# A change to a kernel

A Trainium2 kernel in raw Bass. Each change is traced through the code before it is run; then its result is given, and at the end why.

## The inputs

From the reference program:

~~~python
kernel_name = 'mk_flamingo_gated_d1_seqx_r4_4faa87'
~~~

The reference program's inputs, by name, type and shape:

~~~text
x: float32 [8, 512, 256]
ctx_1024: float32 [8, 512, 256]
g_xattn: float32 [1]
g_ffn: float32 [1]
L0_xattn_wq: float32 [256, 256]
L0_xattn_bq: float32 [256]
L0_xattn_wk: float32 [256, 256]
L0_xattn_bk: float32 [256]
L0_xattn_wv: float32 [256, 256]
L0_xattn_bv: float32 [256]
L0_xattn_wo: float32 [256, 256]
L0_xattn_bo: float32 [256]
L0_xattn_pos_bias: float32 [512, 512]
L0_xattn_gamma: float32 [256]
L0_xattn_beta: float32 [256]
L0_xattn_w1: float32 [256, 1024]
L0_xattn_b1: float32 [1024]
L0_xattn_w2: float32 [1024, 256]
L0_xattn_b2: float32 [256]
L0_ffn_W_r: float32 [256, 256]
L0_ffn_W_k: float32 [256, 256]
L0_ffn_W_v: float32 [256, 256]
L0_ffn_mu_r: float32 [256]
L0_ffn_mu_k: float32 [256]
~~~

## The kernel

This version passes the check below. Parts that the changes do not touch are left out, as marked.

~~~python
from contextlib import ExitStack
import concourse.bass as bass
from concourse import mybir
F32 = mybir.dt.float32
F32R = mybir.dt.float32r
ALU = mybir.AluOpType
ACT = mybir.ActivationFunctionType
AX_X = mybir.AxisListType.X
P = 128
BATCH = 8
T = 512
D = 256
# ... lines 13 to 15 left out
TT = T // P
DC = D // P
# ... lines 18 to 27 left out
FIRST_MID = 1
FIRST_EMB = 3
NU = 8
C_BQ, C_BK, C_GAMMA, C_BETA, C_MUR, C_MUK, C_B1 = range(0, 7 * DC, DC)
# ... lines 32 to 38 left out
def flamingo_gated_block(nc, A_x, A_ctx, A_vec, A_rows, A_far, A_pos, A_wk, A_wq, A_wv, A_wo,
                         A_w1, A_w2, A_fk, A_fr, A_fv, out):
    ctx = ExitStack()
    with ctx:
        def sb(name, cols, dt=F32):
            return ctx.enter_context(nc.sbuf_tensor(name, [P, cols], dt))[:, :]
        def sem(name):
            return ctx.enter_context(nc.semaphore(name))
        ident = sb("ident", P)
# ... lines 48 to 53 stand in the diff
        beta_t = sb("beta_t", D)
        bo_rows = sb("bo_rows", D)
        gamma_rows = sb("gamma_rows", D)
# ... lines 57 to 90 left out
        x1 = sb("x1", TT * D)
        xn_t = sb("xn_t", DC * (T + 1))
        x_in = sb("x_in", TT * D)
        xk = sb("xk", DC * T)
        xk_hi, xk_lo = sb("xk_hi", DC * T, F32R), sb("xk_lo", DC * T, F32R)
        xr = sb("xr", DC * T)
        far_in = xr[:, 0:2 * TT * FAR]
        xr_hi, xr_lo = hid_hi[0], hid_lo[0]
        out_sb = sb("out_sb", TT * D)
# ... lines 100 to 112 left out
        def bank(pair, b=0, n=512):
            o = pair * PAIR + 512 * b
            return ps[:, o:o + n]
        def pair(k):
            return ps[:, k * PAIR:(k + 1) * PAIR]
        x_landed, ctx_landed, again_landed, out_stored = (sem("x_landed"), sem("ctx_landed"), sem("again_landed"),
                                                             sem("out_stored"))
        vec_landed, rows_landed, far_landed = sem("vec_landed"), sem("rows_landed"), sem("far_landed")
# ... lines 121 to 127 left out
        ident_set, const_set, dve_const, act_const = sem("ident_set"), sem("const_set"), sem("dve_const"), sem("act_const")
# ... lines 129 to 138 left out
        norm_done = {k: sem(f"norm_{k}_done") for k in ("head", "mid", "fin")}
        emb_bo_done, ff_sum_done = sem("emb_bo_done"), sem("ff_sum_done")
        a_scaled_done, a_rows_done = sem("a_scaled_done"), sem("a_rows_done")
        emb_done, emb_turned, emb_hi_done, emb_lo_done = (sem("emb_done"), sem("emb_turned"), sem("emb_hi_done"),
                                                          sem("emb_lo_done"))
# ... lines 144 to 154 left out
        beta_w1_done, b1_done = sem("beta_w1_done"), sem("b1_done")
        w1_done, hid_shifted, neg_b1_done = sem("w1_done"), sem("hid_shifted"), sem("neg_b1_done")
        hid_hi_done, hid_lo_done, w2_done, ff_half_done = (sem("hid_hi_done"), sem("hid_lo_done"), sem("w2_done"),
# ... lines 158 to 164 stand in the diff
        relu_k_done, sq_done, sq_hi_done, sq_lo_done, tanh_r_done = (sem("relu_k_done"), sem("sq_done"), sem("sq_hi_done"),
                                                                   sem("sq_lo_done"), sem("tanh_r_done"))
        gated_done, out_done = sem("gated_done"), sem("out_done")
        ek_landed, sums_landed, mid_landed, emb_landed, fin_landed = (sem("ek_landed"), sem("sums_landed"), sem("mid_landed"),
                                                                      sem("emb_landed"), sem("fin_landed"))
        room_filled = sem("room_filled")
        key_room, sum_room, mid_room, emb_room, fin_room = (
            nc.dram_tensor(f"{k}_room", [P * n], F32, kind="Internal").ap()
            for k, n in (("key", PAIR), ("sum", DC * SQ), ("mid", PAIR), ("emb", PAIR), ("fin", PAIR)))
        last_norm_dve, last_sq_lo = sem("last_norm_dve"), sem("last_sq_lo")
        def after(eng, s, count):
            if not isinstance(count, int) or count > 0:
                eng.wait_ge(s, count)
        def most(count, top):
            return min(count, top) if isinstance(count, int) else count
        def has(n):
            return not isinstance(n, int) or 0 <= n < BATCH
        def f32(ap):
            return ap.bitcast(F32)
        def tile(ap, a, n=D):
            return ap[:, a * n:(a + 1) * n]
        def low(eng, dst, src, hi, ready, count, done):
            eng.wait_ge(ready, count)
            eng.tensor_tensor(dst, src, f32(hi), ALU.subtract).then_inc(done, 1)
        def xk_low(eng, n):
            low(eng, xk_lo, xk, xk_hi, xk_hi_done, DC * (n + 1), xk_lo_done)
# ... lines 191 to 202 left out
        fin_blocks, fin_square = xk, out_sb
        def by_squares(ap):
            return ap.rearrange("p (a x j) -> p x a j", a=NB, j=SQ)
        def by_columns(ap):
            return ap.rearrange("p (x a j) -> p x a j", a=NB, j=SQ)
# ... lines 208 to 215 left out
        def fin_moved(n):
            return 16 * NB * (n + 1)
# ... lines 218 to 222 left out
        def mid_stored(n):
            return 16 * (STORES * (n - FIRST_MID) + (1 if n == FIRST_MID else 3))
# ... lines 225 to 228 left out
        def mid_squares(n):
            return FIRST_MID <= n < BATCH - 1
# ... lines 231 to 240 left out
        def ek_low(eng, n):
            low(eng, by_columns(ek_lo), by_squares(ek_square), by_columns(ek_hi), ek_hi_done, n + 1, ek_lo_done)
        def emb_square_low(eng, n):
            low(eng, by_columns(emb_lo), by_squares(emb_square), by_columns(emb_hi), emb_hi_done, n + 1, emb_lo_done)
        def a_square_low(eng, n):
            low(eng, by_columns(a_lo), by_squares(mid_square), by_columns(a_hi), a_hi_done, DC * (n + 1), a_lo_done)
        sum_slots = ek_rows.rearrange("p (c k r) -> p c k r", c=DC, k=3)[:, :, :, 0:TT]
        sum_copies = ek_sums.rearrange("p (c k j) -> p c k j", c=DC, k=1).to_broadcast([P, DC, 3, TT])
        def make_emb(eng, n, p):
            eng.wait_ge(ctx_landed, 16 * (n + 1))
            eng.wait_ge(norm_done["head"], TT * (n + 1))
# ... lines 252 to 266 stand in the diff
            return hid[q % 2], hid_hi[q % 2], hid_lo[q % 2]
        def hid_free(eng, n, q):
            if is_last(n) and q >= 2:
                eng.wait_ge(*((v_done, BATCH) if q == 2 else (wo_done, BATCH)))
            else:
                after(eng, w2_done, NQ * n + q - 1)
        def relu_pair(n, q):
            if is_last(n):
# ... lines 275 to 282 left out
        def chunk(ap, h, c):
            return half(ap, h)[:, D * c:D * (c + 1)]
        def xn_half(h, shift):
# ... lines 286 to 292 stand in the diff
            for n in range(1, BATCH):
                step(n, n % 2)
        def ew_window(j):
# ... lines 296 to 303 left out
        def load_unit(eng, u):
            dst = stage[UNIT_STAGE[u]]
            if u in SQUARES:
                for k, a in enumerate(SQUARES[u]):
                    eng.dma_start(dst[:, 512 * k:512 * (k + 1)].rearrange("p (c n) -> p c n", c=DC),
                                  a.rearrange("(c p) n -> p c n", p=P)).then_inc(unit_landed[u], 16)
            elif u < 4:
                eng.dma_start(dst, A_w1[(u - 2) * P:(u - 1) * P, :]).then_inc(unit_landed[u], 16)
            else:
                eng.dma_start(dst.rearrange("p (c n) -> p c n", c=4),
# ... lines 314 to 318 left out
        def _(sp):
# ... lines 320 to 331 left out
            def store(n):
                sp.wait_ge(out_done, n + 1)
                sp.dma_start(rows_of(out, n), out_sb.rearrange("p (b a d) -> p b a d", b=1, a=TT)).then_inc(out_stored, 16)
# ... lines 335 to 367 left out
            def load_emb(n):
# ... lines 369 to 372 left out
                else:
                    sp.wait_ge(gated_done, n - 3)
# ... lines 375 to 436 left out
        def _(pool):
            def stats(kind, n):
# ... lines 439 to 441 left out
                pool.tensor_tensor(ve[kind], mvs[:, 1], eps_col, ALU.add).then_inc(ve_done[kind], 1)
                if kind != "ff":
                    pool.tensor_tensor(nm[kind], mvs[:, 0], minus_one, ALU.mult).then_inc(ve_done[kind], 1)
# ... lines 445 to 450 left out
                if kind != "ff":
                    pool.wait_ge(rs_done[kind], n + 1)
                    pool.tensor_tensor(nmr[kind], nm[kind], rs[kind], ALU.mult).then_inc(nmr_done[kind], 1)
            def with_row(dst, src, row, op, done):
                r = row.rearrange("p (o d) -> p o d", o=1).to_broadcast([P, TT, D])
                pool.tensor_tensor(dst.rearrange("p (a d) -> p a d", a=TT), src.rearrange("p (a d) -> p a d", a=TT), r, op
                                   ).then_inc(done, 1)
# ... lines 458 to 467 left out
            def unit_low(u):
                pool.wait_ge(w_hi_done, u + 1)
                pool.tensor_tensor(w_lo[u], stage[UNIT_STAGE[u]], f32(w_hi[u]), ALU.subtract).then_inc(w_lo_done[u], 1)
# ... lines 471 to 474 left out
            def x_plus_beta(n):
                pool.wait_ge(dve_const, 3)
                pool.wait_ge(again_landed, 16 * (n + 1))
                add_row(x_beta, beta_t, x_beta_done)
# ... lines 479 to 500 left out
            for a in range(TT):
                v = tile(far_in, TT + a, FAR)
                pool.tensor_scalar(v, v, c_col[:, a:a + 1], None, ALU.mult).then_inc(far_masked, 1)
# ... lines 504 to 507 left out
            low(pool, emb_lo, xk, emb_hi, emb_raw_done, 1, emb_lo_done)
# ... lines 509 to 515 left out
            pool.wait_ge(dve_const, 4)
            def step(i, p):
                a, b, d, e = i - 2, i - 1, i + 1, i + 2
                if has(a):
                    pool.wait_ge(norm_done["fin"], TT * (a + 1))
                ev_low(i)
                if has(d) and d >= FIRST_EMB:
                    emb_square_low(pool, d)
                finish_a(b, 1 - p)
# ... lines 525 to 532 stand in the diff
                y_low(pool, i)
                if i == FIRST_MID:
                    stats("mid", i)
                    scale_a(i, p)
                if has(e):
# ... lines 538 to 544 stand in the diff
                    stats("mid", i)
                if has(e):
                    pool.wait_ge(norm_done["mid"], TT * (i + 1))
# ... lines 548 to 553 stand in the diff
                if has(d):
                    pool.wait_ge(x1_done, TT * (b + 1))
                    ek_low(pool, d)
                stats("fin", b)
            run_steps(pool, step)
            def last_stats(kind, h):
# ... lines 560 to 563 left out
                pool.tensor_tensor(ve[kind][:, cols], mvs[:, 1][:, cols], eps_col[:, cols], ALU.add).then_inc(ve_done[kind], 1)
                if kind == "fin":
                    pool.tensor_tensor(nm[kind][:, cols], mvs[:, 0][:, cols], minus_one[:, cols], ALU.mult
                                       ).then_inc(ve_done[kind], 1)
                pool.wait_ge(ve_done[kind], VE[kind] * (BATCH - 1 + h + 1))
                pool.wait_ge(*((norm_done["fin"], TT * (BATCH - 1)) if kind == "fin" else (x1_done, TT * (BATCH - 1))))
                pool.tensor_tensor(rs[kind][:, cols], ve[kind][:, cols], minus_half[:, cols], ALU.pow
                                   ).then_inc(rs_done[kind], 1)
                if kind == "fin":
                    pool.wait_ge(rs_done[kind], BATCH + h)
                    pool.tensor_tensor(nmr[kind][:, cols], nm[kind][:, cols], rs[kind][:, cols], ALU.mult
                                       ).then_inc(nmr_done["fin"], 1)
            a, b = BATCH - 2, BATCH - 1
            x_plus_beta(b)
# ... lines 578 to 585 left out
            pool.tensor_tensor(half(sq_lo, 0), half(last_xk_t, 0), f32(half(sq_hi, 0)), ALU.subtract).then_inc(sq_lo_done, 1)
        @block.vector
        def _(dve):
# ... lines 589 to 604 left out
            def emb_low(n):
                dve.wait_ge(emb_hi_done, n + 1)
                dve.tensor_tensor(emb_lo, pair(0), f32(emb_hi), ALU.subtract).then_inc(emb_lo_done, 1)
# ... lines 608 to 622 left out
            def keep_values(n, src=1):
# ... lines 624 to 629 left out
                dve.tensor_tensor(val.rearrange("p (a d) -> p a d", a=TT), pair(src).rearrange("p (a d) -> p a d", a=TT),
                                  bv, ALU.add).then_inc(val_done, 1)
# ... lines 632 to 669 left out
            def turn_mid_squares(n):
                dve.wait_ge(norm_done["mid"], TT * (n + 1))
                turn_squares(mid_blocks, norm, mid_turned)
            def turn_emb_squares(n, p):
# ... lines 674 to 676 left out
                else:
                    dve.wait_ge(sq_lo_done, n - 3)
                turn_squares(emb_blocks, emb[p], emb_turned)
            def turn_fin_squares(n):
                dve.wait_ge(norm_done["fin"], TT * (n + 1))
                if has(n + 3):
                    dve.wait_ge(room_filled, emb_stored(n + 3))
                else:
                    dve.wait_ge(sq_lo_done, n)
                turn_squares(fin_blocks, norm, fin_turned)
            def unit_low(u):
# ... lines 688 to 690 left out
                if u in W1_UNITS:
                    k = u - W1_UNITS[0]
                    dve.scalar_tensor_tensor(out=lo, in0=raw, scalar=vec[:, C_GAMMA + k:C_GAMMA + k + 1], in1=hi,
                                             op0=ALU.mult, op1=ALU.subtract).then_inc(w_lo_done[u], 1)
                else:
                    dve.tensor_tensor(lo, raw, hi, ALU.subtract).then_inc(w_lo_done[u], 1)
            def sums_low(n, part):
                dve.wait_ge(sums_hi_done, 2 * n + part + 1)
                r = sums_r[part]
                raw = sums_raw if part == 0 and n >= FIRST_EK else bank(2, part, D)
                dve.tensor_tensor(r[64:FAR], raw[64:FAR], f32(r)[64:FAR], ALU.subtract).then_inc(sums_lo_done, 1)
            def gate_den(n, c):
# ... lines 703 to 706 left out
                dve.scalar_tensor_tensor(out=tile(y, c, T), in0=tile(gate_q, c, T), scalar=1.0, in1=bank(1, c),
                                         op0=ALU.add, op1=ALU.mult).then_inc(den_read, 1)
# ... lines 709 to 711 left out
            def make_y(n):
                for c in range(DC):
                    dve.wait_ge(num_done, DC * n + c + 1)
                    dve.wait_ge(recip_done, DC * n + c + 1)
                    dve.tensor_tensor(tile(y, c, T), bank(2, c), tile(y, c, T), ALU.mult).then_inc(y_done, 1)
            def scale_ff(n):
# ... lines 718 to 722 left out
                for a in range(TT):
                    dve.scalar_tensor_tensor(out=tile(x1_of(n), a), in0=tile(res, a), scalar=mv["ff"][:, 2 * a:2 * a + 1],
                                             in1=gamma_t, op0=ALU.subtract, op1=ALU.mult).then_inc(scaled_done, 1)
            def finish_x1(n):
                dve.wait_ge(rs_done["ff"], n + 1)
                dve.wait_ge(x_beta_done, n + 1)
                for a in range(TT):
                    dve.wait_ge(scaled_done, TT * n + a + 1)
                    dve.scalar_tensor_tensor(out=tile(x1_of(n), a), in0=tile(x1_of(n), a), scalar=rs["ff"][:, a:a + 1],
                                             in1=tile(x_beta, a), op0=ALU.mult, op1=ALU.add).then_inc(x1_done, 1)
            def ff_sum(n, p):
                after(dve, norm_done["mid"], most(TT * (n + 2), TT * BATCH))
                dve.wait_ge(a_rows_done, n + 1)
                for h in range(2):
                    dve.wait_ge(*((ff_half_done, n + 1) if h == 0 else (w2_done, NQ * (n + 1))))
                    dve.tensor_tensor(tile(res, h, 2 * D), bank(3, h), tile(a_rows[p], h, 2 * D), ALU.add
# ... lines 739 to 742 left out
            def fin_stats(n):
                dve.wait_ge(x1_done, TT * (n + 1))
                row_stats("fin", n, x1_of(n))
            def normalise_tiles(kind, src, tiles):
                dst = x_in if kind == "head" else norm
                for a in tiles:
                    dve.tensor_scalar(tile(dst, a), tile(src, a), rs[kind][:, a:a + 1], nmr[kind][:, a:a + 1],
                                      ALU.mult, ALU.add).then_inc(norm_done[kind], 1)
            def normalise_mid(n):
                after(dve, fin_turned, DC * (n - 1))
                dve.wait_ge(nmr_done["mid"], n + 1)
                if n > FIRST_MID and has(n + 1):
                    dve.wait_ge(room_filled, keys_stored(n + 1))
                normalise_tiles("mid", res, range(TT - FIRST_DVE, TT))
            def normalise_fin(n):
                dve.wait_ge(mid_turned, mid_turns(n + 1))
# ... lines 759 to 781 stand in the diff
                dve.wait_ge(gated_done, n + 1)
                dve.scalar_tensor_tensor(out=out_sb, in0=out_sb, scalar=gates[:, 1:2], in1=x1, op0=ALU.mult, op1=ALU.add
                                         ).then_inc(out_done, 1)
            def attention_sum(n, p):
# ... lines 786 to 789 left out
                dve.tensor_tensor(res, pair(2), emb[p], ALU.add).then_inc(res_done, 1)
                dve.wait_ge(res_done, n + 1)
                row_stats("mid", n, res)
            def first_attention_sum():
                dve.wait_ge(emb_bo_done, 1)
                dve.wait_ge(ev_lo_done, 1)
                for h in range(2):
                    dve.wait_ge(*((wo_half_done, 1) if h == 0 else (wo_done, 1)))
                    dve.tensor_tensor(tile(res, h, 2 * D), bank(2, h), tile(emb[0], h, 2 * D), ALU.add
# ... lines 799 to 806 left out
            def a_low(n):
                dve.wait_ge(a_hi_done, DC * (n + 1))
                dve.tensor_tensor(a_lo, pair(2), f32(a_hi), ALU.subtract).then_inc(a_lo_done, 1)
            def make_b1():
                dve.wait_ge(beta_w1_done, 1)
                dve.tensor_tensor(b1, bank(3, 0, HC), vec[:, C_B1:C_B1 + HC], ALU.add).then_inc(b1_done, 1)
                dve.wait_ge(b1_done, 1)
                dve.tensor_scalar(neg_b1, b1, -1.0, None, ALU.mult).then_inc(neg_b1_done, 1)
            def hidden_low(n, q):
                j = NQ * n + q
                shifted, _, lo = hid_of(n, q)
                hid_free(dve, n, q)
                for b in range(2):
                    m = 2 * q + b
                    dve.wait_ge(hid_shifted, 2 * j + b + 1)
                    dve.scalar_tensor_tensor(out=tile(lo, b, T), in0=bank(relu_pair(n, q), b), scalar=neg_b1[:, m:m + 1],
                                             in1=tile(shifted, b, T), op0=ALU.max, op1=ALU.subtract
                                             ).then_inc(hid_lo_done, 1)
            dve.memset(ek_rows, 0.0).then_inc(const_set, 1)
            dve.memset(xn_t[:, 0:1], 0.0).then_inc(const_set, 1)
            dve.memset(xn_t[:, T + 1:T + 2], 0.0).then_inc(const_set, 1)
# ... lines 828 to 840 left out
            dve.wait_ge(vec_landed, 16)
# ... lines 842 to 847 left out
            for j in range(TT):
                dve.wait_ge(ew_hi_done, j // 2 * 2 + 2)
                dve.tensor_tensor(band(ew_lo, j), ew_window(j), f32(band(ew_hi, j)), ALU.subtract
# ... lines 851 to 853 left out
            dve.tensor_tensor(far_c[32:64], bank(1, 1)[32:64], f32(far_c)[32:64], ALU.subtract).then_inc(far_lo_done, 1)
            sums_low(0, 0)
# ... lines 856 to 859 left out
            sums_low(0, 1)
# ... lines 861 to 872 left out
            hidden_low(0, 0)
            keep_values(1, 3)
            dve.wait_ge(act_const, 3)
            dve.tensor_tensor(bias_rows, bias_rows, beta_t, ALU.add).then_inc(dve_const, 1)
            dve.tensor_scalar(gamma_t, gamma_t, gates[:, 0:1], None, ALU.mult).then_inc(dve_const, 1)
# ... lines 878 to 893 stand in the diff
                    sums_low(i, 1)
                    gate_den(i, 1)
                    emb_low(d)
                else:
                    gate_den(i, 1)
                    recip(i, 0)
                    sums_low(i, 1)
                recip(i, 1)
                make_y(i)
                if has(a):
                    mix_k(a)
                    mix_r(a)
# ... lines 906 to 910 left out
                if i == FIRST_MID:
                    attention_sum(i, p)
                    hidden_low(b, 2)
                    normalise_mid(i)
                    turn_mid_squares(i)
                    hidden_low(b, 3)
# ... lines 917 to 919 left out
                else:
# ... lines 921 to 925 left out
                    if has(d):
                        sum_keys(d)
                    hidden_low(b, 2)
# ... lines 929 to 946 stand in the diff
                ff_stats(b)
                scale_ff(b)
# ... lines 949 to 965 stand in the diff
                dve.wait_ge(ff_half_done, BATCH + h)
                dve.wait_ge(a_rows_done, BATCH)
                dve.wait_ge(norm_done["mid"], TT * BATCH)
                dve.tensor_tensor(half(res, h), bank(3, h), half(a_rows[b % 2], h), ALU.add).then_inc(ff_sum_done, 1)
# ... lines 970 to 982 left out
            def last_fin_stats(h):
                dve.wait_ge(x1_done, TT * b + 2 * h + 2)
                last_row_stats("fin", h, x1_of(b))
            def last_scale(h):
                dve.wait_ge(mv_done["ff"], TT * (BATCH - 1) + 2 * h + 2)
                dve.wait_ge(res_done, b)
                for t in (2 * h, 2 * h + 1):
                    dve.scalar_tensor_tensor(out=tile(x1_of(b), t), in0=tile(res, t), scalar=mv["ff"][:, 2 * t:2 * t + 1],
                                             in1=gamma_t, op0=ALU.subtract, op1=ALU.mult).then_inc(scaled_done, 1)
            def last_finish(h):
                dve.wait_ge(rs_done["ff"], BATCH + h)
                dve.wait_ge(x_beta_done, BATCH)
                for t in (2 * h, 2 * h + 1):
                    dve.wait_ge(scaled_done, TT * b + t + 1)
                    dve.scalar_tensor_tensor(out=tile(x1_of(b), t), in0=tile(x1_of(b), t), scalar=rs["ff"][:, t:t + 1],
                                             in1=tile(x_beta, t), op0=ALU.mult, op1=ALU.add).then_inc(x1_done, 1)
            def last_normalise(h):
# ... lines 1000 to 1002 left out
                dve.wait_ge(nmr_done["fin"], BATCH + h)
                t = 2 * h + 1
                dve.tensor_scalar(tile(norm, t), tile(x1_of(b), t), rs["fin"][:, t:t + 1], nmr["fin"][:, t:t + 1],
                                  ALU.mult, ALU.add).then_inc(last_norm_dve, 1)
            def last_difference(h):
                dve.wait_ge(xn_t_done, DC * (BATCH - 1) + h + 1)
                dve.wait_ge(hid_lo_done, 2 * NQ * BATCH)
# ... lines 1010 to 1016 stand in the diff
                                             ).then_inc(done, 1)
            def last_mix_k(h):
                last_mix(last_xk_t, C_MUK, h, xk_done)
            def last_mix_r(h):
                dve.wait_ge(den_read, DC * BATCH)
                last_mix(last_xr_t, C_MUR, h, xr_done)
            def last_xk_low(h):
                dve.wait_ge(xk_hi_done, DC * (BATCH - 1) + h + 1)
                dve.tensor_tensor(half(xk_lo, h), half(last_xk_t, h), f32(half(xk_hi, h)), ALU.subtract
                                  ).then_inc(xk_lo_done, 1)
            def last_xr_low(h):
                dve.wait_ge(xr_hi_done, BATCH + h)
                dve.tensor_tensor(half(xr_lo, h), half(last_xr_t, h), f32(half(xr_hi, h)), ALU.subtract
                                  ).then_inc(xr_lo_done, 1)
            def last_square(h):
                dve.wait_ge(relu_k_done, BATCH + h)
                dve.tensor_tensor(half(last_xk_t, h), half(last_xk_t, h), bank(1, h), ALU.mult).then_inc(sq_done, 1)
            def last_gate(h):
                dve.wait_ge(fv_done, BATCH + h)
                dve.wait_ge(tanh_r_done, BATCH + h)
                dve.scalar_tensor_tensor(out=half(last_y, h), in0=half(last_y, h), scalar=1.0, in1=bank(3, h),
                                         op0=ALU.add, op1=ALU.mult).then_inc(gated_done, 1)
            def last_out(h):
                dve.wait_ge(gated_done, BATCH + h)
                dve.scalar_tensor_tensor(out=half(last_y, h), in0=half(last_y, h), scalar=gates[:, 1:2],
# ... lines 1042 to 1048 stand in the diff
            last_ff_stats(0)
            last_scale(0)
            last_finish(0)
            last_fin_stats(0)
# ... lines 1053 to 1076 left out
            dve.tensor_tensor(half(sq_lo, 1), half(last_xk_t, 1), f32(half(sq_hi, 1)), ALU.subtract).then_inc(last_sq_lo, 1)
# ... lines 1078 to 1081 left out
        def _(act):
            def normalise_tile(kind, src, a):
                act.activation(tile(x_in if kind == "head" else norm, a), tile(src, a), ACT.Identity, bias=nmr[kind][:, a:a + 1],
                               scale=rs[kind][:, a:a + 1]).then_inc(norm_done[kind], 1)
            def normalise(kind, n, src):
                if kind == "head":
                    after(act, emb_done, n)
                elif kind == "mid":
                    after(act, fin_turned, DC * (n - 1))
                else:
                    act.wait_ge(mid_turned, mid_turns(n + 1))
                    act.wait_ge(a_scaled_done, n + 2)
                act.wait_ge(nmr_done[kind], n + 1)
                if kind == "mid" and n > FIRST_MID and has(n + 1):
                    act.wait_ge(room_filled, keys_stored(n + 1))
                for a in range(fin_tiles(n) if kind == "fin" else 0, TT - FIRST_DVE if kind == "mid" else TT):
                    normalise_tile(kind, src, a)
            def unit_high(u):
                act.wait_ge(unit_landed[u], unit_count(u))
                n = unit_cols[u]
                if u in W1_UNITS:
                    k = u - W1_UNITS[0]
                    act.activation(w_hi[u][:, :n], stage[UNIT_STAGE[u]][:, :n], ACT.Identity,
                                   scale=vec[:, C_GAMMA + k:C_GAMMA + k + 1]).then_inc(w_hi_done, 1)
                else:
                    act.activation(w_hi[u][:, :n], stage[UNIT_STAGE[u]][:, :n], ACT.Copy).then_inc(w_hi_done, 1)
            def emb_high(n):
                if n < FIRST_EMB:
                    act.wait_ge(emb_turned, n + 1)
                    act.activation(emb_hi, pair(0), ACT.Copy).then_inc(emb_hi_done, 1)
                else:
                    act.wait_ge(v_done, n)
                    act.wait_ge(emb_landed, emb_moved(n))
                    act.activation(by_columns(emb_hi), by_squares(emb_square), ACT.Copy).then_inc(emb_hi_done, 1)
# ... lines 1116 to 1123 left out
            def exp_q(n, src=1):
                act.wait_ge(q_done, n + 1)
                after(act, den_read, DC * n)
                if n >= FIRST_EK:
                    act.wait_ge(ek_turned, FIRST_EK + DC * (n + 1 - FIRST_EK))
                    act.wait_ge(ek_summed, DC * (n + 1))
                for c in range(DC):
                    act.activation(tile(gate_q, c, T), bank(src, c), ACT.Exp, bias=neg_bq[:, c:c + 1], scale=-1.0
                                   ).then_inc(exp_q_done, 1)
            def ek_high(n):
                after(act, wo_done, n)
                if n < FIRST_EK:
                    act.wait_ge(ek_turned, n + 1)
                    act.activation(ek_hi, pair(0), ACT.Copy).then_inc(ek_hi_done, 1)
                else:
                    act.wait_ge(ek_landed, keys_moved(n))
                    act.activation(by_columns(ek_hi), by_squares(ek_square), ACT.Copy).then_inc(ek_hi_done, 1)
            def sums_high(n, part):
                if part == 0 and n >= FIRST_EK:
                    act.wait_ge(sums_landed, sums_moved(n))
                    raw = sums_raw
                else:
                    act.wait_ge(sums_done, 2 * n + part + 1 if n < FIRST_EK else FIRST_EK + n + 1)
                    raw = bank(2, part, D)
                if part == 0:
                    after(act, den_done, DC * n)
                act.activation(sums_r[part][0:FAR], raw[0:FAR], ACT.Copy).then_inc(sums_hi_done, 1)
            def ev_high(n):
                act.wait_ge(ev_done, n + 1)
                after(act, fv_done, n - 2)
# ... lines 1154 to 1169 stand in the diff
                    act.activation(tile(xk_hi, c, T), tile(xk, c, T), ACT.Copy).then_inc(xk_hi_done, 1)
            def mixed_r_high(n):
                act.wait_ge(xr_done, DC * (n + 1))
# ... lines 1173 to 1175 left out
                act.activation(xr_split(n)[0], xr, ACT.Copy).then_inc(xr_hi_done, 1)
            def relu_k(n):
                act.wait_ge(fk_done, n + 1)
                act.wait_ge(xk_lo_done, n + 1)
                act.activation(xk, pair(k_pair(n)), ACT.Relu).then_inc(relu_k_done, 1)
            def tanh_r(n):
                act.wait_ge(fr_done, n + 1)
                act.activation(xr, pair(r_pair(n)), ACT.Tanh, scale=0.5).then_inc(tanh_r_done, 1)
            def square_high(n):
                act.wait_ge(sq_done, n + 1)
                act.wait_ge(num_done, most(DC * (n + 3), DC * BATCH))
                if n < BATCH - 3:
                    act.wait_ge(fr_done, n + 1)
                act.activation(sq_hi, xk, ACT.Copy).then_inc(sq_hi_done, 1)
            def y_high(n):
                act.wait_ge(y_done, DC * (n + 1))
                act.activation(y_hi, y, ACT.Copy).then_inc(y_hi_done, 1)
            def a_high(n):
                after(act, w1_done, NQ * n)
                if mid_squares(n):
                    act.wait_ge(mid_landed, mid_moved(n))
                    for c in range(DC):
                        act.activation(by_columns(a_hi)[:, TT * c:TT * (c + 1)], by_squares(mid_square)[:, TT * c:TT * (c + 1)],
                                       ACT.Copy).then_inc(a_hi_done, 1)
                else:
                    act.wait_ge(mid_turned, mid_turns(n))
                    for c in range(DC):
                        act.activation(tile(a_hi, c, T), bank(2, c), ACT.Copy).then_inc(a_hi_done, 1)
            def hidden_high(n, q):
                j = NQ * n + q
                if j == 0:
                    act.wait_ge(neg_b1_done, 1)
                shifted, hi, _ = hid_of(n, q)
                act.wait_ge(w1_done, j + 1)
                hid_free(act, n, q)
                for b in range(2):
                    m = 2 * q + b
                    act.activation(tile(hi, b, T), bank(relu_pair(n, q), b), ACT.Relu,
                                   bias=b1[:, m:m + 1]).then_inc(hid_hi_done, 1)
                after(act, hid_lo_done, 2 * (j - 1))
                for b in range(2):
                    m = 2 * q + b
                    act.wait_ge(hid_hi_done, 2 * j + b + 1)
                    act.activation(tile(shifted, b, T), f32(tile(hi, b, T)), ACT.Identity,
                                   bias=neg_b1[:, m:m + 1]).then_inc(hid_shifted, 1)
# ... lines 1221 to 1232 left out
            act.wait_ge(vec_landed, 16)
            act.activation(neg_bq, vec[:, C_BQ:C_BQ + DC], ACT.Copy, scale=-1.0).then_inc(act_const, 1)
            act.activation(gates[:, 0:1], vec[:, C_GX:C_GX + 1], ACT.Tanh).then_inc(act_const, 1)
            act.activation(gates[:, 2:3], vec[:, C_GF:C_GF + 1], ACT.Tanh).then_inc(act_const, 1)
# ... lines 1237 to 1248 left out
            for j in range(TT):
                act.wait_ge(pos_turned, j // 2 + 1)
                act.activation(band(ew_hi, j), ew_window(j), ACT.Copy).then_inc(ew_hi_done, 1)
            ek_high(0)
            act.wait_ge(far_turned, 1)
            act.activation(far_c[0:FAR], bank(1, 1)[0:FAR], ACT.Copy).then_inc(far_hi_done, 1)
            sums_high(0, 0)
            normalise("head", 1, x_in)
            act.activation(tile_rows, far_in[:, 0:TT * FAR], ACT.Copy).then_inc(tile_rows_done, 1)
# ... lines 1258 to 1261 left out
            sums_high(0, 1)
            act.activation(xk, pair(0), ACT.Copy).then_inc(emb_raw_done, 1)
# ... lines 1264 to 1266 left out
            normalise("mid", 0, res)
            exp_q(1, 0)
            a_high(0)
            exp_keys(1)
            hidden_high(0, 0)
            normalise("head", 2, x_in)
            ek_high(1)
            hidden_high(0, 1)
            sums_high(1, 0)
            ev_high(1)
            def step(i, p):
                a, b, d, e = i - 2, i - 1, i + 1, i + 2
                if d == FIRST_EK:
                    act.wait_ge(v_done, d)
# ... lines 1281 to 1292 stand in the diff
                    mixed_high(a)
                    mixed_r_high(a)
                if has(d):
# ... lines 1296 to 1298 left out
                if is_last(i):
# ... lines 1300 to 1302 left out
                hidden_high(b, 2)
                if has(a) and not is_last(i):
                    tanh_r(a)
                    square_high(a)
                if i == FIRST_MID:
# ... lines 1308 to 1314 stand in the diff
                    if has(d):
# ... lines 1316 to 1333 stand in the diff
                act.wait_ge(mid_turned, mid_turns(BATCH - 1))
                act.wait_ge(a_scaled_done, BATCH)
                act.wait_ge(fin_turned, DC * b)
                act.wait_ge(nmr_done["fin"], BATCH + h)
                t = 2 * h
                act.activation(tile(norm, t), tile(x1_of(b), t), ACT.Identity, bias=nmr["fin"][:, t:t + 1],
                               scale=rs["fin"][:, t:t + 1]).then_inc(norm_done["fin"], 1)
            def last_turned_copy(h):
                act.wait_ge(xr_done, DC * b)
                act.wait_ge(fin_turned, DC * (BATCH - 1) + h + 1)
                act.activation(xn_half(h, 1), bank(3, h).rearrange("p (c t) -> p c t", c=DC), ACT.Copy).then_inc(xn_t_done, 1)
            def last_xk_high(h):
                act.wait_ge(fk_done, b)
                act.wait_ge(xk_done, DC * (b + h + 1))
                act.activation(half(xk_hi, h), half(last_xk_t, h), ACT.Copy).then_inc(xk_hi_done, 1)
            def last_xr_high(h):
                act.wait_ge(ff_half_done, BATCH + 1)
                act.wait_ge(xr_done, DC * (b + h + 1))
                act.activation(half(xr_hi, h), half(last_xr_t, h), ACT.Copy).then_inc(xr_hi_done, 1)
# ... lines 1353 to 1356 left out
            def last_square_high(h):
                act.wait_ge(fv_done, b)
                act.wait_ge(sq_done, BATCH + h)
                act.activation(half(sq_hi, h), half(last_xk_t, h), ACT.Copy).then_inc(sq_hi_done, 1)
            def last_tanh_r(h):
                act.wait_ge(y_lo_done, BATCH)
                act.wait_ge(fr_done, BATCH + h)
                act.activation(half(last_y, h), bank(2, h), ACT.Tanh, scale=0.5).then_inc(tanh_r_done, 1)
# ... lines 1365 to 1370 stand in the diff
            last_normalise(0)
            square_high(a)
            last_turned_copy(0)
# ... lines 1374 to 1387 left out
        def _(pe):
            def mm(o, s, m, start, stop):
                return pe.matmul(o, s, m, start=start, stop=stop, skip_group_check=True)
            def turn(dst, src, done, by_chunk=False):
                for c in range(DC):
# ... lines 1393 to 1395 left out
                    if by_chunk or c == DC - 1:
                        last.then_inc(done, 1)
            def turn_back(dst, src, done):
# ... lines 1399 to 1402 left out
                last.then_inc(done, 1)
            def unit(u, k):
                return w_hi[u][:, 512 * k:512 * (k + 1)], w_lo[u][:, 512 * k:512 * (k + 1)]
            def channels_out(dst, w, act_hi, act_lo, lo_ready, lo_count, done, hi_ready=None, hi_count=0):
# ... lines 1407 to 1419 left out
                last.then_inc(done, 1)
            def rows_out(dst, w, act_hi, act_lo, lo_ready, lo_count, done, half_done=None, between=None, split=False,
# ... lines 1422 to 1437 left out
                if half_done is None and not split:
# ... lines 1439 to 1442 left out
                    low_part(range(TT)).then_inc(done, 1)
# ... lines 1444 to 1529 left out
            def channels_and_beta(dst, w, m, done):
# ... lines 1531 to 1539 left out
                pe.wait_ge(emb_lo_done, 2)
# ... lines 1541 to 1544 left out
                last.then_inc(done, 1)
# ... lines 1546 to 1559 left out
            def add_hidden(n, q, high=True, rest=True):
                _, hi, lo = hid_of(n, q)
                def add(part, act_part, a, last_part):
# ... lines 1563 to 1571 left out
                if high:
# ... lines 1573 to 1575 left out
                    for a in range(TT):
                        add(hi_lo, hi, a, False)
# ... lines 1578 to 1580 left out
                for a in range(TT):
                    last = add(hi_only, lo, a, True)
# ... lines 1583 to 1585 left out
            def turn_fin(n):
                pe.wait_ge(norm_done["fin"], TT * (n + 1))
                relus_read(most(NQ * (n + 1) + 2, NQ * BATCH))
# ... lines 1589 to 1594 left out
                channels_out(k_pair(n), unit(6, 0), xk_hi, xk_lo, xk_lo_done, n + 1, fk_done, xk_hi_done, DC * n)
            def ffn_r(n):
                if n < BATCH - 3:
# ... lines 1598 to 1604 stand in the diff
            def ffn_v(n, before_low=None):
                pe.wait_ge(sq_hi_done, n + 1)
                if n < BATCH - 3:
# ... lines 1608 to 1610 left out
                rows_out(value_pair(n), unit(7, 0), sq_hi, sq_lo, sq_lo_done, n + 1, fv_done, before_low=before_low)
# ... lines 1612 to 1833 left out
def kernel(x, ctx_1024, g_xattn, g_ffn, L0_xattn_wq, L0_xattn_bq, L0_xattn_wk, L0_xattn_bk, L0_xattn_wv, L0_xattn_bv,
# ... lines 1835 to 1841 left out
    vec = np.concatenate([columns(v) for v in (L0_xattn_bq, L0_xattn_bk, L0_xattn_gamma, L0_xattn_beta,
# ... lines 1843 to 1867 left out
~~~

## The check

Each version is built for the chip and then run in the instruction-level simulator with its race detector on. The run must end, and the outputs must be finite and agree with the reference within bounds. A version can fail by a data race, a semaphore race, a deadlock, NaN or inf, wrong values, a read of memory that it has not written, or a refusal by the build. The simulator fills memory that was never written with NaN and refuses most reads of bytes that still belong to an earlier tile.

## Change 1, to the kernel above

~~~diff
--- before.py
+++ after.py
@@ -48,6 +48,7 @@
         vec = sb("vec", NVEC)
         neg_bq = sb("neg_bq", DC)
         gates = sb("gates", 3)
+        one_less_mu = sb("one_less_mu", 2 * DC)
         b1 = sb("b1", HC)
         neg_b1 = sb("neg_b1", HC)
         gamma_t = sb("gamma_t", D)
@@ -158,7 +159,7 @@
                                                            sem("ff_half_done"))
         x_beta_done, scaled_done, x1_done = sem("x_beta_done"), sem("scaled_done"), sem("x1_done")
         fin_turned, xn_t_done, delta_done = sem("fin_turned"), sem("xn_t_done"), sem("delta_done")
-        xk_done, xr_done = sem("xk_done"), sem("xr_done")
+        xk_done, xr_done, mu_k_done, mu_r_done = sem("xk_done"), sem("xr_done"), sem("mu_k_done"), sem("mu_r_done")
         xk_hi_done, xk_lo_done, xr_hi_done, xr_lo_done = (sem("xk_hi_done"), sem("xk_lo_done"), sem("xr_hi_done"),
                                                               sem("xr_lo_done"))
         fk_done, fr_done, fv_done = sem("fk_done"), sem("fr_done"), sem("fv_done")
@@ -252,15 +253,6 @@
             eng.tensor_tensor(emb[p], x_in, emb[p], ALU.add).then_inc(emb_done, 1)
         def is_last(n):
             return isinstance(n, int) and n == BATCH - 1
-        def delta_of(eng, n):
-            after(eng, out_stored, 16 * n)
-            if n < BATCH - 2:
-                eng.wait_ge(xn_t_done, DC * (n + 1))
-            for c in range(DC):
-                o = c * (T + 1)
-                eng.wait_ge(xn_t_done, DC * n + c + 1)
-                eng.tensor_tensor(tile(out_sb, c, T), xn_t[:, o + 1:o + 1 + T], xn_t[:, o:o + T],
-                                  ALU.subtract).then_inc(delta_done, 1)
         def hid_of(n, q):
             if is_last(n) and q >= 2:
                 return (hid[q % 2],) + ((emb_hi, emb_lo) if q == 2 else (ek_hi, ek_lo))
@@ -286,7 +278,7 @@
             return xn_t.rearrange("p (c t) -> p c t", c=DC)[:, :, 2 * P * h + shift:2 * P * (h + 1) + shift]
         last_delta_t, last_xk_t, last_xr_t, last_y = hid[0], hid[1], gate_q, y
         def fin_tiles(n):
-            return TT - 1 if n == BATCH - 2 else TT
+            return TT - 1 if n == BATCH - 2 else TT // 2
         def x1_of(n):
             return emb[BATCH % 2] if is_last(n) else x1
         def run_steps(eng, step):
@@ -525,8 +517,6 @@
                 if has(d):
                     emb_plus_bo(d, 1 - p)
                 if has(a):
-                    delta_of(pool, a)
-                if has(a):
                     pool.wait_ge(xr_done, DC * (a + 1))
                     xk_low(pool, a)
                     xr_low(pool, a)
@@ -538,7 +528,8 @@
                     stats("head", e)
                 if has(a) and is_last(i):
                     sq_low(pool, a)
-                x_plus_beta(b)
+                if i == FIRST_MID or is_last(i):
+                    x_plus_beta(b)
                 if has(a) and not is_last(i):
                     sq_low(pool, a)
                 if i != FIRST_MID:
@@ -548,6 +539,9 @@
                     make_emb(pool, e, p)
                 if i != FIRST_MID:
                     scale_a(i, p)
+                if i != FIRST_MID and not is_last(i):
+                    pool.wait_ge(out_done, a + 1)
+                    x_plus_beta(b)
                 if is_last(i):
                     finish_a(i, p)
                 stats("ff", b)
@@ -759,23 +753,24 @@
                 dve.wait_ge(a_scaled_done, n + 2)
                 dve.wait_ge(nmr_done["fin"], n + 1)
                 normalise_tiles("fin", x1_of(n), range(fin_tiles(n)))
-            def mixed(n, dst, mu, done, chunks):
-                for c in chunks:
-                    dve.wait_ge(delta_done, DC * n + c + 1)
-                    dve.scalar_tensor_tensor(out=tile(dst, c, T), in0=tile(out_sb, c, T), scalar=vec[:, mu + c:mu + c + 1],
-                                             in1=xn_t[:, c * (T + 1):c * (T + 1) + T], op0=ALU.mult, op1=ALU.add
+            def mixed(n, dst, mu, ready, done):
+                for c in range(DC):
+                    k = mu - C_MUR + c
+                    dve.wait_ge(ready, DC * n + c + 1)
+                    dve.scalar_tensor_tensor(out=tile(dst, c, T), in0=xn_t[:, c * (T + 1):c * (T + 1) + T],
+                                             scalar=one_less_mu[:, k:k + 1], in1=tile(dst, c, T), op0=ALU.mult, op1=ALU.add
                                              ).then_inc(done, 1)
-            def mix_k(n, chunks=range(DC)):
-                dve.wait_ge(emb_lo_done, most(n + 4, BATCH))
-                mixed(n, xk, C_MUK, xk_done, chunks)
-            def mix_r(n, chunks=range(DC)):
-                mixed(n, xr, C_MUR, xr_done, chunks)
+            def mix_k(n):
+                mixed(n, xk, C_MUK, mu_k_done, xk_done)
+            def mix_r(n):
+                mixed(n, xr, C_MUR, mu_r_done, xr_done)
             def square(n):
                 dve.wait_ge(relu_k_done, n + 1)
                 dve.tensor_tensor(xk, xk, pair(k_pair(n)), ALU.mult).then_inc(sq_done, 1)
             def gate_ffn(n):
                 dve.wait_ge(fv_done, n + 1)
                 dve.wait_ge(tanh_r_done, n + 1)
+                after(dve, out_stored, 16 * n)
                 dve.scalar_tensor_tensor(out=out_sb, in0=xr, scalar=1.0, in1=pair(value_pair(n)), op0=ALU.add, op1=ALU.mult
                                          ).then_inc(gated_done, 1)
             def make_out(n):
@@ -878,16 +873,15 @@
             dve.wait_ge(dve_const, 2)
             dve.tensor_scalar(beta_t, beta_t, gates[:, 0:1], None, ALU.mult).then_inc(dve_const, 1)
             dve.tensor_scalar(gates[:, 1:2], gates[:, 2:3], 0.5, None, ALU.mult).then_inc(dve_const, 1)
+            dve.tensor_scalar(one_less_mu, vec[:, C_MUR:C_MUR + 2 * DC], -1.0, 1.0, ALU.mult, ALU.add).then_inc(dve_const, 1)
             keys_low(1)
             weigh_values(1)
             hidden_low(0, 1)
-            dve.wait_ge(dve_const, 4)
+            dve.wait_ge(dve_const, 5)
             def step(i, p):
                 a, b, d, e = i - 2, i - 1, i + 1, i + 2
                 if i < FIRST_EK:
                     sums_low(i, 0)
-                else:
-                    hidden_low(b, 1)
                 gate_den(i, 0)
                 if d == FIRST_EK:
                     recip(i, 0)
@@ -929,18 +923,17 @@
                     attention_sum(i, p)
                     if not is_last(i):
                         normalise_mid(i)
+                        turn_mid_squares(i)
                     hidden_low(b, 3)
                     if is_last(i):
                         normalise_mid(i)
-                    else:
-                        turn_mid_squares(i)
                 if has(a):
                     gate_ffn(a)
+                    if has(d):
+                        sums_low(d, 0)
                     make_out(a)
                 if is_last(i):
                     a_low(i)
-                if has(d):
-                    sums_low(d, 0)
                 if has(e):
                     turn_emb_squares(e, p)
                 ff_sum(b, 1 - p)
@@ -949,17 +942,18 @@
                 if mid_squares(i):
                     a_square_low(dve, i)
                 finish_x1(b)
-                fin_stats(b)
                 if has(d):
                     keep_values(d)
+                fin_stats(b)
+                if i == FIRST_MID:
+                    sums_low(d, 0)
+                if has(d):
                     weigh_values(d)
+                hidden_low(i, 0)
+                hidden_low(i, 1)
+                normalise_fin(b)
                 if not is_last(i):
-                    normalise_fin(b)
                     turn_fin_squares(b)
-                hidden_low(i, 0)
-                if is_last(i):
-                    hidden_low(i, 1)
-                    normalise_fin(b)
             run_steps(dve, step)
             a, b = BATCH - 2, BATCH - 1
             def last_sum(h):
@@ -1010,7 +1004,7 @@
                 dve.tensor_tensor(half(last_delta_t, h).rearrange("p (c t) -> p c t", c=DC), xn_half(h, 1), xn_half(h, 0),
                                   ALU.subtract).then_inc(delta_done, 1)
             def last_mix(dst, mu, h, done):
-                dve.wait_ge(delta_done, DC * (BATCH - 1) + h + 1)
+                dve.wait_ge(delta_done, h + 1)
                 for c in range(DC):
                     dve.scalar_tensor_tensor(out=chunk(dst, h, c), in0=chunk(last_delta_t, h, c),
                                              scalar=vec[:, mu + c:mu + c + 1], in1=xn_half(h, 0)[:, c], op0=ALU.mult, op1=ALU.add
@@ -1042,7 +1036,6 @@
                                          in1=half(x1_of(b), h), op0=ALU.mult, op1=ALU.add).then_inc(out_done, 1)
             hidden_low(b, 2)
             hidden_low(b, 3)
-            delta_of(dve, a)
             mix_k(a)
             mix_r(a)
             last_sum(0)
@@ -1154,16 +1147,31 @@
                 act.activation(ev_hi, val, ACT.Copy).then_inc(ev_hi_done, 1)
             def turned_copy(n):
                 after(act, xr_done, DC * n)
+                if n < BATCH - 2:
+                    act.wait_ge(fin_landed, fin_moved(n))
                 for c in range(DC):
                     o = c * (T + 1) + 1
                     if n == BATCH - 2:
                         act.wait_ge(fin_turned, DC * n + c + 1)
                         act.activation(xn_t[:, o:o + T], bank(2, c), ACT.Copy).then_inc(xn_t_done, 1)
                     else:
-                        act.wait_ge(fin_landed, fin_moved(n))
-                        act.activation(by_columns(xn_t[:, o:o + T]),
-                                       by_squares(fin_square)[:, TT * c:TT * (c + 1)], ACT.Copy
+                        act.activation(by_columns(xn_t[:, o:o + T]), by_squares(fin_square)[:, TT * c:TT * (c + 1)], ACT.Copy
                                        ).then_inc(xn_t_done, 1)
+            def scaled_copy(n, out, mu, done):
+                for c in range(DC):
+                    scale = vec[:, mu + c:mu + c + 1]
+                    if n == BATCH - 2:
+                        act.activation(tile(out, c, T), bank(2, c), ACT.Copy, scale=scale).then_inc(done, 1)
+                    else:
+                        act.activation(by_columns(tile(out, c, T)), by_squares(fin_square)[:, TT * c:TT * (c + 1)], ACT.Copy,
+                                       scale=scale).then_inc(done, 1)
+            def scaled_copies(n):
+                act.wait_ge(vec_landed, 16)
+                act.wait_ge(emb_lo_done, most(n + 4, BATCH))
+                after(act, sq_lo_done, n)
+                after(act, gated_done, n)
+                scaled_copy(n, xk, C_MUK, mu_k_done)
+                scaled_copy(n, xr, C_MUR, mu_r_done)
             def mixed_high(n):
                 for c in range(DC):
                     act.wait_ge(xk_done, DC * n + c + 1)
@@ -1281,12 +1289,14 @@
                     emb_high(d)
                 if has(a) and is_last(i):
                     turned_copy(a)
+                    scaled_copies(a)
                 sums_high(i, 1)
                 if i == 1:
                     unit_high(6)
                     unit_high(7)
                 if has(a) and not is_last(i):
                     turned_copy(a)
+                    scaled_copies(a)
                 if not is_last(i):
                     y_high(i)
                 if has(a):
@@ -1308,7 +1318,6 @@
                     hidden_high(b, 3)
                     normalise("mid", i, res)
                     normalise("head", e, x_in)
-                    ek_high(d)
                 else:
                     if has(e):
                         normalise("head", e, x_in)
@@ -1316,18 +1325,23 @@
                         ek_high(d)
                     hidden_high(b, 3)
                     normalise("mid", i, res)
-                if has(d):
+                if i == FIRST_MID:
+                    exp_q(d, 2)
+                    a_high(i)
+                    ek_high(d)
                     sums_high(d, 0)
-                    exp_q(d, 2)
-                a_high(i)
+                else:
+                    if has(d):
+                        sums_high(d, 0)
+                        exp_q(d, 2)
+                    a_high(i)
                 hidden_high(i, 0)
+                hidden_high(i, 1)
                 if has(d):
                     ev_high(d)
-                hidden_high(i, 1)
+                normalise("fin", b, x1)
                 if has(e):
                     emb_high(e)
-                if is_last(i):
-                    normalise("fin", b, x1)
             run_steps(act, step)
             a, b = BATCH - 2, BATCH - 1
             def last_normalise(h):
@@ -1365,6 +1379,7 @@
             hidden_high(b, 2)
             hidden_high(b, 3)
             turned_copy(a)
+            scaled_copies(a)
             mixed_high(a)
             mixed_r_high(a)
             relu_k(a)
@@ -1598,7 +1613,7 @@
                     pe.wait_ge(ek_done, DC * (n + 4))
                 else:
                     pe.wait_ge(y_done, DC * BATCH)
-                pe.wait_ge(xn_t_done, DC * (n + 1))
+                pe.wait_ge(mu_r_done, DC * (n + 1))
                 pe.wait_ge(xr_hi_done, n + 1)
                 hi, lo = xr_split(n)
                 rows_out(r_pair(n), unit(6, 1), hi, lo, xr_lo_done, n + 1, fr_done)
~~~

### Trace

1. The hunks in order.
   - `one_less_mu` is added, [P, 4] F32 (16 bytes per partition), with semaphores `mu_k_done` and `mu_r_done`.
   - `delta_of` goes, with its `out_stored` and `xn_t_done` waits.
   - `fin_tiles` becomes 2 (3 for n=6), so ACT shares the fin normalisation.
   - Pool loses `delta_of` and moves `x_plus_beta(b)` behind `out_done`.
   - DVE's `mixed` uses `xn_t`, `one_less_mu` and its own destination. `gate_ffn` gains `out_stored`.
   - `dve_const` reaches 5.
   - DVE reorders `hidden_low(.,1)`, `turn_mid_squares`, `sums_low(d,0)`, `keep_values` and `normalise_fin`.
   - `last_mix` waits `h + 1`.
   - ACT gains `scaled_copies`, reorders its step and runs `normalise("fin", b, x1)` every step.
   - PE waits `mu_r_done` in `ffn_r`.

2. Arithmetic. The old result was mu*(x[t+1]-x[t]) + x[t]. The new one is ACT's mu*x[t+1] plus (1-mu)*x[t]. With DC=2, `C_MUR`=8 and `C_MUK`=10, so `vec[:, 8:12]` fills the four columns of `one_less_mu`. `k = mu - C_MUR + c` gives 0,1 for R and 2,3 for K. `-1.0, 1.0, MULT, ADD` gives 1-mu. The algebra is equal.

3. Is `one_less_mu` written before it is read? Its increment is the fifth on `dve_const`, all on DVE. `dve.wait_ge(dve_const, 5)` stands before the loop, and DVE waited `vec_landed` earlier. Pool's waits for 3 and 4 still mean `beta_t` and the gate, because the new increment comes last.

4. `mixed` no longer waits `xn_t_done`. Can it read `xn_t` early? Every caller runs `turned_copy(n)` and then `scaled_copies(n)` on ACT. The Trainium skill describes ACT's queue as strict FIFO and says an engine-attached increment fires on completion, so `mu_k_done` at DC*n+c+1 comes after both turned copies. The rewrite of `xn_t` still waits `xr_done, DC * n`, which follows the last mixed read.

5. WAR on `xk` and `xr`. For n=0 the waits are `emb_lo_done` 4; for n=3 they are `emb_lo_done` 7, `sq_lo_done` 3 and `gated_done` 3; for n=6 they are 8, 6 and 6. `sq_lo_done` n covers the last readers of `xk` for batch n-1, and `gated_done` n covers `gate_ffn(n-1)` reading `xr`. `xk` is also `fin_blocks`. The DMA out of it is finished because `turned_copy` first waits `fin_landed, fin_moved(n)`. The `emb_lo_done` wait taken from `mix_k` now precedes both writes.

6. Can ACT hang on those waits? In step i=2, `emb_lo_done` 4 needs `emb_square_low(pool, 3)`. That follows `norm_done["fin"]` of batch 0 and `ev_low(2)`, fed by ACT's step 1 tail (`ev_high(2)`, `normalise("fin", 0)`, `emb_high(3)`). At i=7 the min gives 8, met by pool's step 6. No cycle appears.

7. `out_sb` was overwritten by the removed difference. It now holds `fin_square` until ACT's second scaled copy. Its next writer, `gate_ffn(n)`, waits `tanh_r_done`, which rests on `fr_done`, and `ffn_r` waits `mu_r_done, DC * (n + 1)`. The lost `out_stored` wait reappears there. The DMA fill of `out_sb` is left out; its guard cannot have been pool's `delta_of`, which came after the landing.

8. PSUM for n=6: the copies read `bank(2, c)` three times. The old guard at `ffn_r` was `xn_t_done` 14. The new one is `mu_r_done` 14, met after the final read. `ffn_k` reaches PE earlier, but in the passing version it could run only after mixing, and the pair-2 guard stood at `ffn_r`, so the reuse of that pair is there.

9. Fin split. For b=0..5 DVE does tiles 0,1 and ACT 2,3; for b=6 it is 0..2 and 3. Four increments per batch remain. Does ACT's read of `x1` race with `scale_ff` of the next batch? DVE formerly read `x1` itself. `turn_fin_squares(b)` at the end of DVE's step waits `norm_done["fin"], TT*(n+1)`, so both ACT reads are finished before DVE's next step. After b=6, `x1_of(7)` is an `emb` buffer. Writes to `norm` wait `mid_turned` and `a_scaled_done`, and the next mid waits `fin_turned`.

10. DVE order. Previously `hidden_low(b, 1)` opened step i≥2; now `hidden_low(i, 1)` ends each step. With the prologue's (0,1) every quarter runs once. ACT's `hidden_high(i,1)` needs `hid_lo_done` only through (b,3), two quarters back, and precedes `normalise("fin")` in its queue. PE's position for that w1 is left out. ACT already ran it in this step, so nothing printed closes a loop.

11. `turn_mid_squares(i)` before `hidden_low(b,3)`: ACT's mid normalise follows `hidden_high(b,3)`, which needs `2*(j-1)`, that is `hidden_low` through (b,1). DVE has already issued (b,2). Step 1 uses the same order. The names behind `mid_blocks` are left out.

12. `sums_low(d, 0)` before `make_out(a)`: it needs ACT's `sums_high(d,0)`, hence `sums_landed` and `den_done`, neither of which comes from `make_out` on the printed lines. If SP queued `store(a)` ahead of the sums load this would hang, but that order is left out. At i=1 it sits after `fin_stats(0)`, while ACT's `ek_high(2)` and `sums_high(2,0)` need only earlier work. `exp_q(2,2)` now precedes `ek_high(2)` and needs `q_done` 3; PE's order is left out.

13. Pool: `x_plus_beta(b)` waits `out_done, a + 1`. `make_out(a)` precedes `finish_x1(b)`, which needs `x_beta_done`. What `gate_ffn(a)` needs (`sq_low(a)`) and what the mid stats need both precede that wait in pool's queue. At i=1 and i=7 the earlier position is used, so `x_beta_done` still counts eight.

14. `delta_done` now has only `last_difference` increments, so `h + 1` is exact. `xn_t_done` is still 14 before the tail.

15. No fault is found in the printed lines. The riskiest new access is ACT's read of `x1` tiles 2 and 3 against DVE's next `scale_ff`, closed by the `norm_done["fin"]` wait in `turn_fin_squares`. What remains is a hang through the unseen SP or PE order. The forecast is a pass.

Verdict before the run: it passes the check (chance of passing: 73 in 100).

### Result

The version passed the check.

## Why change 1 passed

A near version deadlocked:

~~~text
DeadlockException: Deadlock detected!
simulate(): machine quiescent with 46 timeline(s) still parked — deadlock:
  core 0 I-2438: parked on SemWait { wait: SyncWait { sync_type: semaphore, id: 222, ant_name: Some("delta_done"), wait_mode: sem_ge_imm, wait_value: Some(15), wait_reg: None }, receive_overhead_ns: 7 }
  core 0 I-3363: parked on SemWait { wait: SyncWait { sync_type: semaphore, id: 223, ant_name: Some("xk_done"), wait_mode: sem_ge_imm, wait_value: Some(16), wait_reg: None }, receive_overhead_ns: 8 }
[cut]
~~~

From that version to this one:

~~~diff
--- before.py
+++ after.py
@@ -1005,5 +1005,5 @@
                                   ALU.subtract).then_inc(delta_done, 1)
             def last_mix(dst, mu, h, done):
-                dve.wait_ge(delta_done, DC * (BATCH - 1) + h + 1)
+                dve.wait_ge(delta_done, h + 1)
                 for c in range(DC):
                     dve.scalar_tensor_tensor(out=chunk(dst, h, c), in0=chunk(last_delta_t, h, c),
@@ -1167,4 +1167,5 @@
                                        scale=scale).then_inc(done, 1)
             def scaled_copies(n):
+                act.wait_ge(vec_landed, 16)
                 act.wait_ge(emb_lo_done, most(n + 4, BATCH))
                 after(act, sq_lo_done, n)
~~~

It could most easily have broken at a count on a semaphore that lost producers. `delta_of` supplied DC increments of `delta_done` for each of the seven batches 0 to 6, 14 in all. With it removed, only `last_difference(h)` increments `delta_done`, at most 2. `dve.wait_ge(delta_done, h + 1)` matches that: 1 for h=0, 2 for h=1.

The near version kept `DC * (BATCH - 1) + h + 1`, which is 15 for h=0. Its message shows I-2438 parked on `delta_done` at 15, a value two increments cannot reach. The second line, I-3363 on `xk_done` at 16, is likely ACT's `last_xk_high(0)`, which waits `DC * (b + h + 1)` = 16. Batches 0 to 6 give 14 and the missing two come from `last_mix_k(0)`, stuck behind the first wait.

The rule is the code's own: a `wait_ge` passes only if the remaining increments reach its value. The added `act.wait_ge(vec_landed, 16)` is not what frees the deadlock; ACT already waits that value before `neg_bq`.

On the printed lines the other new reads are ordered by `dve_const` (`one_less_mu`), `fin_landed` or `fin_turned` (the sources of the scaled copies), `mu_k_done` and `mu_r_done` (`mixed`) and `nmr_done["fin"]` (ACT's read of `x1`); for batches 0 to 5, `norm_done["fin"]` holds back the next write of `x1`. The simulator run passed; a chip run is not run.

The trace in hindsight. The forecast was right. Step 14 decided it: `delta_done` now counts 1 and 2, so `h + 1` is exact, and the near version's park at 15 agrees.

Step 4 is loose in "`mixed` no longer waits `xn_t_done`": the old `mixed` waited `delta_done`, and it was `delta_of` that waited `xn_t_done`. Step 5 is too wide in "`turned_copy` first waits `fin_landed, fin_moved(n)`": that holds for n=0 to 5; at n=6 it waits `fin_turned`, and `turn_fin_squares` is not called for batch 6. Step 10 is false in "`hidden_low(i, 1)` ends each step": `normalise_fin(b)` follows it, and `turn_fin_squares(b)` when i is not last.

Steps 7, 8, 10, 11 and 12 rested partly on left-out SP, PE or naming lines; the pass settles that these orders did not hang or race in the simulator.

To carry over. When a change removes a block that increments a semaphore, recount every remaining wait on that semaphore, the tail's included, against the increments that are left.
